# A change to a kernel

A Trainium2 kernel in raw Bass. Each change is traced through the code before it is run; then its result is given, and at the end why.

## The inputs

From the reference program:

~~~python
kernel_name = 'mk_prb_d2_jaxref_r8_b1c2cc'
~~~

The reference program's inputs, by name, type and shape:

~~~text
L0_attn_x: float32 [8, 256, 256]
L0_attn_W: float32 [256, 256]
L0_attn_lam_logit: float32 [4]
L0_attn_eta: float32 [4]
L0_attn_gamma: float32 [256]
L0_attn_beta: float32 [256]
L0_ffn_Wg: float32 [8, 256, 256]
L0_ffn_Wu: float32 [8, 256, 256]
L0_ffn_Wd: float32 [8, 256, 256]
L0_ffn_Ga: float32 [2, 256, 64]
L0_ffn_Gb: float32 [2, 64, 256]
L0_ffn_Ua: float32 [2, 256, 64]
L0_ffn_Ub: float32 [2, 64, 256]
L0_ffn_Da: float32 [2, 256, 64]
L0_ffn_Db: float32 [2, 64, 256]
L0_ffn_Wr: float32 [256, 8]
L0_ffn_temperature: float32 [1]
L1_attn_Wr: float32 [256, 256]
L1_attn_Wk: float32 [256, 256]
L1_attn_Wv: float32 [256, 256]
L1_attn_Wo: float32 [256, 256]
L1_attn_decay: float32 [256]
L1_attn_gn_weight: float32 [256]
L1_attn_gn_bias: float32 [256]
L1_ffn_gate_w: float32 [8, 256]
L1_ffn_expert_w: float32 [8, 256, 256]
L1_ffn_expert_b: float32 [8, 256]
~~~

## The kernel

This version passes the check below. Parts that the changes do not touch are left out, as marked.

~~~python
import math
from contextlib import ExitStack
import numpy as np
import concourse.bass as bass
from concourse import mybir
from concourse.alu_op_type import AluOpType as ALU
F32 = mybir.dt.float32
F32R = mybir.dt.float32r
I32 = mybir.dt.int32
U32 = mybir.dt.uint32
ACT = mybir.ActivationFunctionType
AX = mybir.AxisListType
P = 128
BATCH, TIME, D = 8, 256, 256
E = 8
RANK = 64
LORA = 6
KC = D // P
GB = 2
GT = GB * TIME
# ... lines 21 to 35 stand in the diff
BIAS_ROWS = (0, 32, 64)
# ... lines 37 to 43 left out
NAMES = [f"gate{ORDER[0]}", f"up{ORDER[0]}"]
# ... lines 45 to 48 left out
NAMES = NAMES[:-1] + ["r", "k", "v"] + NAMES[-1:] + [f"down{ORDER[E - 1]}", "o"] + [f"expert{_e}" for _e in range(E)]
WHERE = {name: n for n, name in enumerate(NAMES)}
# ... lines 51 to 53 left out
CHUNKS = ((0, 1), (1, 2), (2, 4), (4, 5), (5, 8), (8, 10), (10, 13), (13, 17), (17, 21), (21, 25), (25, 28),
# ... lines 55 to 66 left out
        self.eng, self.sem, self.count = eng, sem, 0
# ... lines 68 to 71 left out
def build(nc, x, weights, lora_gu, lora_down, small, bias, gamma_row, beta_row, sorted_rows, expert_rows, part, out):
    ctx = ExitStack()
    with ctx:
        def sb(name, shape, dt=F32):
            return ctx.enter_context(nc.sbuf_tensor(name, shape, dt))
        def sem(name):
            return ctx.enter_context(nc.semaphore(name))
        w_hi_at = (nc.sbuf_base + 31) // 32 * 32
        w_hi = sb("w_hi", [P, MATS, KC, D], F32R)
        w_lo_at = nc.sbuf_base
# ... lines 82 to 129 left out
        slots = sb("slots", [P, LAST * TILES, 2], U32)
# ... lines 131 to 144 left out
        owner_at = spent("up2")[0:1, 0, 128:160].bitcast(I32)
        rows_at = spent("up2")[0:1, 0, 160:192].bitcast(I32)
        def over(label, tile_at, name, count=1):
            return nc.alloc_sbuf_tensor_at(label, [P, count * KC * D], F32, offset=tile_at + WHERE[name] * KC * D * 4)
        stage = [over(f"stage_{n}", w_hi_at, n)[:, :].rearrange("p (i d) -> p i d", i=2)
                 for n in ("gate2", "up2", "gate3", "up3")]
        pieceT_hi = [w_hi[:, WHERE[n], :, :].rearrange("p k (i s) -> p k i s", i=2) for n in ("down2", "down3")]
        pieceT_lo = [w_lo[:, WHERE[n], :, :].rearrange("p k (i s) -> p k i s", i=2) for n in ("down2", "down3")]
        made = [over(f"made_{n}", tile_at, n)[:, :].rearrange("p (i d) -> p i d", i=2)
# ... lines 154 to 159 stand in the diff
        mv0 = sb("mv0", [P, TILES, 2])
# ... lines 161 to 200 left out
        GU = [G0, U0, G1, U1]
        DN = [D0, D1]
        MT = [M0, M1]
# ... lines 204 to 258 left out
        down_added = sem("down_added")
# ... lines 260 to 262 left out
        yT_lo_ready = sem("yT_lo_ready")
# ... lines 264 to 270 left out
        rkv_ps = sem("rkv_ps")
# ... lines 272 to 282 left out
        result_ready = sem("result_ready")
# ... lines 284 to 295 left out
        part_loaded = sem("part_loaded")
        ids_made = sem("ids_made")
        table_ready = sem("table_ready")
# ... lines 299 to 301 left out
        unit_lo_ready = sem("unit_lo_ready")
# ... lines 303 to 309 stand in the diff
            return tile[:, WHERE[name], k, cols]
        def load_x(eng, g, half):
            source = x[bass.ds(g * GT + half * 2 * P, 2 * P), :]
            eng.dma_start(rows[g % 2][:, 2 * half:2 * half + 2, :], source.rearrange("(t p) d -> p t d", p=P))\
                .then_inc(x_loaded[half], 16)
        def half_cols(h):
            return slice(h * TIME, (h + 1) * TIME)
# ... lines 317 to 323 left out
            return yT_lo if g < LAST else mid_lo[:, 1, :, :]
# ... lines 325 to 331 stand in the diff
        @block.sync
        def _(sp):
            def load_chunk(c):
                first, end = CHUNKS[c]
                sp.dma_start(w_raw[:, first:end, :], weights[:, first:end, :]).then_inc(chunk_loaded[c], 16)
            def load_gu(e):
                rows = slice(e * RANK, (e + 1) * RANK)
                sp.dma_start(gu_factors[rows, :, :], lora_gu[rows, :, :]).then_inc(lora_gu_loaded[e], 16)
            load_x(sp, 0, 0)
            for c in range(6):
                load_chunk(c)
            sp.dma_start(beta[:, :], beta_row[:, :].partition_broadcast(P)).then_inc(beta_loaded, 16)
# ... lines 344 to 346 left out
            sp.dma_start(down_factors[:, :, :], lora_down[:, :, :]).then_inc(lora_down_loaded, 16)
            sp.wait_ge(bias_made, 1)
            for row in BIAS_ROWS:
                sp.dma_start(bias_raw[row:row + E, :], bias[:, :]).then_inc(bias_loaded, 16)
            for c in range(7, len(CHUNKS)):
                load_chunk(c)
            sp.wait_ge(toep_made, 1)
            sp.dma_start(gamma[:, :], gamma_row[:, :].partition_broadcast(P)).then_inc(gamma_loaded, 16)
            for half in range(2):
                load_x(sp, 1, half)
            def clear(dram, zeros):
                for e in range(E + 1):
                    empty = dram[e * REGION:min((e + 1) * REGION, E * REGION + P), :].rearrange("(n p) d -> p n d", p=P)
                    sp.dma_start(empty, zeros.broadcast_to([P, empty.shape[1], D])).then_inc(cleared, 16)
            sp.wait_ge(zero_made, 1)
            clear(sorted_rows, weighted[0][:, 0:1, :])
            clear(expert_rows, weighted[0][:, 0:1, :])
            for g in range(2):
                for t in range(TILES):
                    sp.wait_ge(result_ready, at(g, TILES, t + 1))
                    sp.dma_start(part[g * GT + t * P:g * GT + (t + 1) * P, :], rows[g % 2][:, t, :])\
                        .then_inc(part_stored, 16)
                sp.wait_ge(part_stored, at(g, 16 * TILES, 16 * TILES))
                for half in range(2):
                    load_x(sp, g + 2, half)
            sp.wait_ge(table_ready, 1)
            _, at_row = nc.values_load_multi_w_load_instructions(
                rows_at[:, 0:PIECES], engines=[nc.sync.engine], min_val=0, max_val=E * REGION,
                skip_runtime_bounds_check_because="the table holds an expert's region and a block inside it")
            sp.wait_ge(scattered, at(LAST, 16 * 2 * TILES, 0))
            sp.wait_ge(gu_ps, at(LAST, 4 * E, 8))
            def load_unit(u):
                if u >= STAGES:
                    sp.wait_ge(unit_T_ps, u - STAGES + 1)
# ... lines 381 to 383 left out
            def store_unit(u):
                sp.wait_ge(unit_evicted, u + 1)
# ... lines 386 to 390 left out
            for u in range(UNITS):
                store_unit(u)
                if u + STAGES < UNITS:
                    load_unit(u + STAGES)
                if u == UNITS // 2:
                    sp.wait_ge(gu_ps, at(LAST, 4 * E, 20))
                    for g in range(2):
# ... lines 398 to 404 stand in the diff
        def _(pool):
# ... lines 406 to 438 left out
            pool.wait_ge(down_added, at(0, 2 * E, 2 * FIRST_BETA))
# ... lines 440 to 456 left out
            def scan_add(g):
                pool.wait_ge(gamma_loaded, 16)
                for t in range(TILES):
# ... lines 460 to 466 stand in the diff
                        .then_inc(scan_added, 1)
# ... lines 468 to 483 left out
            def scatter(g):
                pool.wait_ge(cleared, 16 * 2 * (E + 1))
                pool.wait_ge(slots_ready, g + 1)
                for t in range(TILES):
                    for j in range(2):
                        pool.wait_ge(weighted_ready, at(g, 2 * TILES, 2 * t + j + 1))
                        q = g * TILES + t
                        nc.gpsimd.indirect_dma_start(sorted_rows[:, :],
# ... lines 492 to 507 stand in the diff
                    add_beta(g + 1)
                if g == 0:
                    add_beta(1)
                if g < LAST:
                    count_chosen(g)
                    scatter(g)
                    if g == LAST - 1:
                        pool.wait_ge(gu_ps, at(LAST, 4 * E, 4))
# ... lines 516 to 531 stand in the diff
                n = WHERE[name]
# ... lines 533 to 536 left out
            def passes(out_ap, pairs, first=True, last=True):
                n = 0
                for a_hi, a_lo, b_hi, b_lo in pairs:
                    for a, b in ((a_hi, b_hi), (a_hi, b_lo), (a_lo, b_hi)):
                        ins = nc.tensor.matmul(out_ap, a, b, start=(first and n == 0),
# ... lines 542 to 602 left out
            def gate_up(g, e, chunks=range(KC)):
# ... lines 604 to 630 left out
            def project_rkv_half(g, h):
# ... lines 632 to 639 left out
            def transpose_y(g):
                for t in range(TILES):
                    pe.wait_ge(yn_ready, at(g, TILES, t + 1))
                    for k in range(KC):
                        ins = nc.tensor.transpose(MT[k][:, t * P:(t + 1) * P], ln[:, t, k * P:(k + 1) * P],
                                                  ident[:, :])
                        if t == TILES - 1:
                            ins.then_inc(yT_ps, 1)
# ... lines 648 to 657 left out
            def unit_transpose(u):
# ... lines 659 to 668 left out
            def unit_product(u, owners):
# ... lines 670 to 680 left out
            def project_rkv(g, c, tiles=WHOLE):
                cols = slice(tiles.start * P, tiles.stop * P)
                for name, bank in (("r", GU[2 * c]), ("k", GU[2 * c + 1]), ("v", DN[c])):
                    if c == 0:
                        need(name)
                    passes(bank[:, cols], [(w_at(w_hi, name, k, slice(c * P, (c + 1) * P)),
                                            w_at(w_lo, name, k, slice(c * P, (c + 1) * P)),
                                            yT_hi[:, k, cols], yT_lo[:, k, cols]) for k in range(KC)])\
                        .then_inc(rkv_ps, 1)
            def expert_pair(g, job):
                pair, t = job // TILES, job % TILES
# ... lines 692 to 697 left out
                elif job < 4:
                    pe.wait_ge(k_used if job % 2 else r_ready, at(g, KC, c + 1))
                elif job > 5:
                    pe.wait_ge(y_added, job - 5)
                cols = slice(t * P, (t + 1) * P)
                first = WHERE[f"expert{2 * pair}"]
# ... lines 704 to 707 left out
            def moments(g, step):
                pe.wait_ge(moments_ready, at(g, 2, step + 1))
                bank = late_banks(g)[1]
                src = mv_g[:, :, 0] if step == 0 else spread_g[:, :]
                nc.tensor.matmul(bank[:, 4 * step:4 * step + GB], mean_w, src, start=True, stop=True)\
                    .then_inc(moments_ps, 1)
            def transpose_gates(g):
                pe.wait_ge(gates_ready, at(g, 1, 1))
                if g < LAST:
                    pe.wait_ge(place_ready, g + 1)
                for t in range(TILES):
                    ins = nc.tensor.transpose(late_banks(g)[0][0:BIAS_K, t * P:(t + 1) * P], gates_wide[:, t, :],
                                              ident[:, :])
                ins.then_inc(gatesT_ps, 1)
# ... lines 722 to 735 left out
            for _ in range(WARMUPS):
# ... lines 737 to 740 left out
            gate_up(0, 0, [1])
            pe.wait_ge(routers_ready, 1)
            router(M0, 0, xT_hi, xT_lo, logit0_ps)
            def unit(u, owners):
# ... lines 745 to 768 stand in the diff
                        pe.wait_ge(logit0_ready, 1)
# ... lines 770 to 777 left out
                    if g == 0 and e == 4:
                        pe.wait_ge(lora_added, 4)
                        pe.wait_ge(lora_down_loaded, 16)
                        for i in (4, 5):
# ... lines 782 to 802 stand in the diff
                down(g, E - 1)
                if nxt is not None:
                    pe.wait_ge(silu_ready, at(g, 2 * E, 2 * E))
                    pe.wait_ge(mid_ready, at(g, 2 * E, 2 * E))
                    pe.wait_ge(xT_lo_ready, at(nxt, KC, KC))
                    gate_up(nxt, 0, [0])
                    pe.wait_ge(down_added, at(g, 2 * E, 2 * E - 1))
                    router(D0, 0, xT_hi, xT_lo, logit0_ps)
                    transpose_y(g)
                    gate_up(nxt, 0, [1])
                    logits(g)
                    pe.wait_ge(silu_ready, at(nxt, 2 * E, 2))
                    pe.wait_ge(mid_ready, at(nxt, 2 * E, 2))
                    pe.wait_ge(logit0_ready, at(nxt, 1, 1))
                    pe.wait_ge(down_added, at(g, 2 * E, 2 * E))
                    for c in range(KC):
# ... lines 819 to 842 stand in the diff
                        if job == 4:
                            transpose_gates(g)
                        if job == 5:
                            moments(g, 0)
                        if job == 7:
                            moments(g, 1)
# ... lines 849 to 852 left out
        def _(act):
# ... lines 854 to 863 left out
            def x_high(g):
                for k in range(KC):
                    act.wait_ge(xT_ps, at(g, KC, k + 1))
                    copy(xT_hi[:, k, :], MT[k][:, :]).then_inc(xT_hi_ready, 1)
            def z_high(g):
                for b in range(GB):
                    act.wait_ge(z_ps, at(g, GB, b + 1))
                    copy(z_hi[:, :, b, :], halves_of(MT[b])).then_inc(z_hi_ready, 1)
            def silu(g, e, c, mid_used=True):
# ... lines 873 to 875 left out
                nc.scalar.activation(mid[:, c, :], GU[2 * c][:, :], ACT.Silu).then_inc(silu_ready, 1)
            def mid_high(g, e, c):
                act.wait_ge(mid_ready, at(g, 2 * E, 2 * e + c + 1))
                copy(mid_hi[:, e % 2, c, :], mid[:, c, :]).then_inc(mid_hi_ready, 1)
# ... lines 880 to 882 left out
            def route_exp(g):
                act.wait_ge(route_dve, at(g, 1, 1))
                nc.scalar.activation(th_e[:, 0, :, :], dist[:, :, :], ACT.Tanh, scale=-1.0 / (2 * 0.1))\
                    .then_inc(route_act, 1)
                nc.scalar.activation(th_e[:, 1, :, :], dist[:, :, :], ACT.Tanh, scale=-1.0 / (2 * 0.3))\
                    .then_inc(route_act, 1)
            def scan_norm(g):
                act.wait_ge(scan_stats_ready, at(g, 1, 1))
                for t in range(TILES):
                    nc.scalar.activation(scan_part[:, t, :], MT[t % 2][:, (t // 2) * D:(t // 2 + 1) * D],
                                         ACT.Identity, scale=rstd_h[:, t:t + 1], bias=shift_h[:, t:t + 1])\
                        .then_inc(scan_normed, 1)
            def x_norm(g):
                act.wait_ge(x_shift_ready, at(g, 1, 1))
                for t in (2, 3):
                    nc.scalar.activation(ln[:, t, :], rows[g % 2][:, t, :], ACT.Identity, scale=rstd0[:, t:t + 1],
                                         bias=shift0[:, t:t + 1]).then_inc(xn_act_ready, 1)
# ... lines 900 to 924 left out
            def tanh_r_half(g, h):
                act.wait_ge(rkv_ps, at(g, 6, 3 * h + 1))
                act.wait_ge(att_out, at(g, KC, h))
                nc.scalar.activation(r_half[:, :], GU[2 * h][:, :], ACT.Tanh, scale=0.5).then_inc(r_ready, 1)
# ... lines 929 to 931 left out
            def weigh(g, tiles):
# ... lines 933 to 940 left out
            def gates_out(g):
                act.wait_ge(gatesT_ps, at(g, 1, 1))
                copy(gatesT[:, :], late_banks(g)[0][0:BIAS_K, :]).then_inc(gatesT_ready, 1)
# ... lines 944 to 952 left out
            def unit_high(u):
                act.wait_ge(unit_T_ps, u + 1)
                if u >= 2:
                    act.wait_ge(unit_ps, u - 1)
                n = len(UNIT_TILES[u])
                copy(pieceT_hi[u % 2][:, :, 0:n, :],
                     unit_banks(u)[0][:, :].rearrange("p (k i s) -> p k i s", k=KC, i=2)[:, :, 0:n, :])\
                    .then_inc(unit_hi_ready, 1)
            def unit_out(u):
                act.wait_ge(unit_ps, u + 1)
                if u >= RINGS:
                    act.wait_ge(made_stored[u % RINGS],
                                16 * sum(len(UNIT_TILES[n]) for n in range(u % RINGS, u, RINGS)))
                n = len(UNIT_TILES[u])
                copy(made[u % RINGS][:, 0:n, :], unit_banks(u)[1][:, 0:n * D].rearrange("p (i d) -> p i d", i=n))\
                    .then_inc(unit_evicted, 1)
            def unit(u):
                unit_high(u)
                if u:
# ... lines 972 to 1002 stand in the diff
                        z_high(g)
# ... lines 1004 to 1009 left out
                def y_high():
                    for k in range(KC):
                        act.wait_ge(yT_ps, at(g, KC, k + 1))
                        copy(yT_hi[:, k, :], MT[k][:, :]).then_inc(yT_hi_ready, 1)
                if nxt is not None:
                    x_high(nxt)
                    silu(nxt, 0, 0)
                    y_high()
                    mid_high(nxt, 0, 0)
# ... lines 1019 to 1041 stand in the diff
                        att_norm(g, c)
                    for c in range(KC):
                        att_high(g, c)
                    for t in range(TILES):
                        act.wait_ge(result_ready, at(g, TILES, t + 1))
# ... lines 1047 to 1051 left out
        def _(dve):
# ... lines 1053 to 1083 left out
            def x_stats(g):
                for t in range(TILES):
                    if t % 2 == 0:
                        dve.wait_ge(x_loaded[t // 2], at(g, 16, 16))
                    ins = v.bn_stats(stats0[:, t, :], rows[g % 2][:, t, :])
                return ins
            def x_norm(g, last_stats):
# ... lines 1091 to 1098 left out
            def x_low(g):
                for k in range(KC):
                    dve.wait_ge(xT_hi_ready, at(g, KC, k + 1))
                    low(xT_lo[:, k, :], MT[k][:, :], xT_hi[:, k, :]).then_inc(xT_lo_ready, 1)
# ... lines 1103 to 1137 left out
            def route_middle(g):
                dve.wait_ge(route_act, at(g, 3, 1))
                front(v.tensor_scalar(dist[:, :, :], th0[:, :, :], 0.5, 0.5 - CENTER, ALU.mult, ALU.add))
                v.scalar_tensor_tensor(dist[:, :, :], dist[:, :, :], -1.0, dist[:, :, :], ALU.mult, ALU.max)\
                    .then_inc(route_dve, 1)
            w, fall = th_e[:, 0, :, :], th_e[:, 1, :, :]
            def route_best(g):
# ... lines 1145 to 1155 left out
            def route_end(g):
# ... lines 1157 to 1181 left out
            def mid_low(g, e, chunks=range(KC)):
                for c in chunks:
                    dve.wait_ge(mid_hi_ready, at(g, 2 * E, 2 * e + c + 1))
                    low(mid_lo[:, e % 2, c, :], mid[:, c, :], mid_hi[:, e % 2, c, :]).then_inc(mid_lo_ready, 1)
            def down_add(g, e, halves=range(2)):
                if e == (0 if g else FIRST_BETA):
                    dve.wait_ge(beta_added, at(g, 1, 1))
                for t in [2 * h + i for h in halves for i in range(2)]:
                    if t % 2 == 0:
                        dve.wait_ge(down_ps, at(g, 2 * E, 2 * e + t // 2 + 1))
                    ins = v.scalar_tensor_tensor(rows[g % 2][:, t, :], DN[t // 2][:, (t % 2) * D:(t % 2 + 1) * D],
                                                 weight0[:, t, ORDER[e]:ORDER[e] + 1], rows[g % 2][:, t, :],
# ... lines 1194 to 1200 stand in the diff
                dve.wait_ge(rkv_ps, at(g, 6, 3 * h + 3))
# ... lines 1202 to 1207 stand in the diff
                                               att_late[:, c, h, :], 0.0, ALU.mult, ALU.add)
# ... lines 1209 to 1216 left out
            def y_add(g, h):
                down_add(g, E - 1, [h])
                dve.wait_ge(down_added, at(g, 2 * E, 2 * (E - 1) + h + 1))
                for t in (2 * h, 2 * h + 1):
                    ins = v.bn_stats(stats1[:, t, :], rows[g % 2][:, t, :])
                return ins
            def y_norm(g, last_stats):
                norm_end(back, last_stats, stats1, mv1, rstd1)
                for t in range(TILES):
                    v.tensor_scalar(ln[:, t, :], rows[g % 2][:, t, :], mv1[:, t, 0:1], rstd1[:, t:t + 1],
                                    ALU.subtract, ALU.mult).then_inc(yn_ready, 1)
            def y_low(g):
                for k in range(KC):
                    dve.wait_ge(yT_hi_ready, at(g, KC, k + 1))
                    low(yT_lo[:, k, :], MT[k][:, :], yT_hi[:, k, :]).then_inc(yT_lo_ready, 1)
# ... lines 1232 to 1239 left out
            def gates_end(g):
                dve.wait_ge(th1_ready, at(g, 1, 1))
                v.tensor_scalar(top_w[:, :, 0], th1[:, :], 0.5, 0.5, ALU.mult, ALU.add)
                back(v.tensor_scalar(top_w[:, :, 1], th1[:, :], -0.5, 0.5, ALU.mult, ALU.add))
                back(v.tensor_tensor(picked[:, :, :, :], hot[:, :, :, :],
                                     top_w[:, :, :].unsqueeze(3).broadcast_to([P, TILES, 2, E]), ALU.mult))
                back(v.tensor_tensor(gates[:, :, :], picked[:, :, 0, :], picked[:, :, 1, :], ALU.add))
            def weigh_rows(g):
                back(v.tensor_tensor(row_gain[:, :, :], top_w[:, :, :],
                                     rstd1[:, :].unsqueeze(2).broadcast_to([P, TILES, 2]), ALU.mult))
                v.scalar_tensor_tensor(row_shift[:, :, :], mv1[:, :, 0:1].broadcast_to([P, TILES, 2]), -1.0,
                                       row_gain[:, :, :], ALU.mult, ALU.mult).then_inc(row_gain_ready, 1)
            def find_places(g):
# ... lines 1253 to 1261 left out
                v.tensor_copy(slots[:, g * TILES:(g + 1) * TILES, :], slot_f[:, :, :]).then_inc(slots_ready, 1)
            def make_table():
# ... lines 1264 to 1282 left out
                v.tensor_scalar(owner_at, owner, float(WHERE["expert0"]), None, ALU.add).then_inc(table_ready, 1)
            def unit_low(u):
                dve.wait_ge(unit_hi_ready, u + 1)
                n = len(UNIT_TILES[u])
                if u >= 2:
                    dve.wait_ge(unit_ps, u - 1)
                low(pieceT_lo[u % 2][:, :, 0:n, :],
                    unit_banks(u)[0][:, :].rearrange("p (k i s) -> p k i s", k=KC, i=2)[:, :, 0:n, :],
                    pieceT_hi[u % 2][:, :, 0:n, :]).then_inc(unit_lo_ready, 1)
            def spread_gates(g):
# ... lines 1293 to 1295 left out
                    ins = v.tensor_copy(parts[:, :, n, :].bitcast(F32R), gates[:, :, :])
# ... lines 1297 to 1303 stand in the diff
                    .then_inc(k_used, 1)
                dve.wait_ge(rkv_ps, at(g, 6, 3 * c + 3))
# ... lines 1306 to 1311 stand in the diff
                                               att[:, c, b, :], 0.0, ALU.mult, ALU.add)
# ... lines 1313 to 1321 left out
            def moments_start(g):
                carry_wait()
                v.bn_aggr(mv_g[:, 0, :], stats_g[:, 0, :])
                v.bn_aggr(mv_g[:, 1, :], stats_g[:, 1, :]).then_inc(moments_ready, 1)
                dve.wait_ge(moments_ready, at(g, 2, 1))
            def moments_middle(g):
                dve.wait_ge(moments_ps, at(g, 2, 1))
                back(v.tensor_copy(mean_g[:, :], late_banks(g)[1][:, 0:GB]))
                back(v.tensor_tensor(spread_g[:, :], mv_g[:, :, 0], mean_g[:, :], ALU.subtract))
                back(v.tensor_tensor(spread_g[:, :], spread_g[:, :], spread_g[:, :], ALU.mult))
                v.tensor_tensor(spread_g[:, :], spread_g[:, :], mv_g[:, :, 1], ALU.add)\
                    .then_inc(moments_ready, 1)
            def moments_end(g):
# ... lines 1335 to 1342 left out
            def pair_add(g, job):
                pair, t = job // TILES, job % TILES
                dve.wait_ge(y_ps, job + 1)
# ... lines 1346 to 1352 left out
            def result(g):
# ... lines 1354 to 1357 left out
                for t in range(TILES):
                    if t % 2 == 0:
                        dve.wait_ge(proj_ps, at(g, 2, t // 2 + 1))
# ... lines 1361 to 1366 stand in the diff
                    dve.wait_ge(const_made, 5)
                    setup(v.tensor_scalar(lam[:, 0, :], lam[:, 0, :], 0.5, 0.5, ALU.mult, ALU.add))
                unit, run = carry_gain[:, 0, :], carry_gain[:, 1, :]
                for k in scans:
                    setup(v.tensor_tensor_scan(run, lam[:, 0, k:k + 1].broadcast_to([P, TIME]), unit, 0.0,
                                               ALU.mult, ALU.add))
                    setup(v.scalar_tensor_tensor(gamma[:, :], run, lam[:, 1, k:k + 1],
                                                 gamma[:, :] if k else unit, ALU.mult, ALU.add))
# ... lines 1375 to 1416 left out
            mid_low(0, 0)
            route_start(0, M0)
            mid_mul(0, 1, [0])
            route_middle(0)
            route_best(0)
# ... lines 1422 to 1463 stand in the diff
                        make_carry_gain(e // 3)
                if nxt is not None:
                    x_low(nxt)
                    y_add(g, 0)
                    y_norm(g, y_add(g, 1))
                    mid_mul(nxt, 0, [0])
                    y_low(g)
                    route_start(nxt)
# ... lines 1472 to 1502 stand in the diff
                        if job == 3:
# ... lines 1504 to 1510 stand in the diff
           L0_ffn_Wu, L0_ffn_Wd, L0_ffn_Ga, L0_ffn_Gb, L0_ffn_Ua, L0_ffn_Ub, L0_ffn_Da, L0_ffn_Db, L0_ffn_Wr,
# ... lines 1512 to 1550 left out
    sorted_rows, expert_rows = [nc.dram_tensor(n, (E * REGION + P, D), F32).ap() for n in ("sorted_rows", "expert_rows")]
# ... lines 1552 to 1555 left out
~~~

## The check

Each version is built for the chip and then run in the instruction-level simulator with its race detector on. The run must end, and the outputs must be finite and agree with the reference within bounds. A version can fail by a data race, a semaphore race, a deadlock, NaN or inf, wrong values, a read of memory that it has not written, or a refusal by the build. The simulator fills memory that was never written with NaN and refuses most reads of bytes that still belong to an earlier tile. The race detector takes semaphore waits and drains, with what follows from them, as order. Queue order serves between TensorE's matmuls and transposes, except in the row-tile case below; on another engine it does not order a compute instruction's write after an earlier compute instruction's read, whatever the distance. It also counts as data races, when nothing orders them, two engines on one PSUM bank and 32-partition quadrant, reads included; two matmuls from different row tiles of one tiling mode into one bank and quadrant; and two Pool instructions in which different Q7 cores both read or both write the same 16 partitions, the cores being counted from each operand's start partition. A wait on an engine's compute instruction covers its earlier compute instructions. Most reads of SBUF or PSUM bytes last written under another tensor's name are refused, padding included.

## Change 1, to the kernel above

~~~diff
--- before.py
+++ after.py
@@ -21,15 +21,15 @@
 TILES = GT // P
 GROUPS = BATCH // GB
 LAST = GROUPS - 1
-SCAN_AT = (5, 4, 4, 4)
-NORM_AT = (4, 5, 5, 5)
+SCAN_AT = (5, 5, 5, 5)
+NORM_AT = (4, 6, 6, 6)
 REGION = LAST * GT
 PIECES = 2 * LAST * GT // P + E - 1
 UNITS = (PIECES + 1) // 2
 UNIT_TILES = [range(2 * u, min(2 * u + 2, PIECES)) for u in range(UNITS)]
 STAGES = 4
 RINGS = 4
-LATE_UNITS = 4
+WIDE_UNITS = range(4, 9)
 SCANS = 4
 PAIRS = E // 2
 JOBS = PAIRS * TILES
@@ -154,6 +154,9 @@
                 for tile_at, n in ((w_lo_at, "gate3"), (w_lo_at, "up3"), (w_hi_at, "gate4"), (w_hi_at, "up4"))]
         sums_of = [over(f"sums_{n}", w_hi_at, n, 2)[:, :].rearrange("p (t d) -> p t d", t=TILES) for n in ("gate5", "gate6")]
         sums_of.append(rows[(LAST - 1) % 2][:, :, :])
+        fetched = [[over(f"fetched_{n}", tile_at, n, 2)[:, :].rearrange("p (t d) -> p t d", t=TILES) for n in pair]
+                   for tile_at, pair in ((w_lo_at, ("gate5", "gate6")), (w_lo_at, ("gate7", "gate4")),
+                                         (w_hi_at, ("gate7", "r")))]
         att = ln[:, :, :].rearrange("p (c b) t -> p c b t", c=KC)
         att_late = ln[:, :, :].rearrange("p (b c) t -> p c b t", c=KC)
         stats0 = sb("stats0", [P, TILES, 6])
@@ -303,7 +306,9 @@
         unit_ps = sem("unit_ps")
         unit_evicted = sem("unit_evicted")
         made_stored = [sem(f"made_stored{n}") for n in range(RINGS)]
-        summed = [sem(f"summed{n}") for n in range(LAST * TILES)]
+        fetched_rows = [sem(f"fetched_rows{n}") for n in range(LAST * TILES)]
+        first_added = sem("first_added")
+        summed = sem("summed")
         def at(g, per, n):
             return g * per + n
         def w_at(tile, name, k, cols=slice(0, D)):
@@ -325,7 +330,7 @@
         def late_banks(g):
             return MT if g < LAST else DN
         def unit_banks(u):
-            return MT if u < UNITS - LATE_UNITS else GU[2:4]
+            return (GU[2 + u % 2], DN[(u + 1) % 2]) if u in WIDE_UNITS else MT
         def halves_of(bank):
             return bank[:, :].rearrange("p (n d) -> p n d", n=2)
         block = ctx.enter_context(nc.Block())
@@ -398,7 +403,7 @@
                         sp.dma_start(sums_of[g], part[g * GT:(g + 1) * GT, :].rearrange("(t p) d -> p t d", p=P))\
                             .then_inc(part_loaded, 16)
             for n in range(LAST * TILES):
-                sp.wait_ge(summed[n], 32)
+                sp.wait_ge(summed, n // 2 + 1)
                 sp.dma_start(out[n * P:(n + 1) * P, :], sums_of[n // TILES][:, n % TILES, :]).then_inc(stored, 16)
             sp.wait_ge(stored, 16 * TILES * GROUPS)
         @block.gpsimd
@@ -460,7 +465,7 @@
                     pool.wait_ge(scan_normed, at(g, TILES, t + 1))
                     nc.gpsimd.tensor_tensor(scan_part[:, t, :], scan_part[:, t, :], gamma[:, :], ALU.mult)\
                         .then_inc(scan_scaled, 1)
-                pool.wait_ge(down_added, at(g, 2 * E, 2 * (SCAN_AT[g] + (g > 0)) + 2))
+                pool.wait_ge(down_added, at(g, 2 * E, 2 * SCAN_AT[g] + 2))
                 for t in range(TILES):
                     pool.wait_ge(scan_scaled, at(g, TILES, t + 1))
                     nc.gpsimd.tensor_tensor(rows[g % 2][:, t, :], rows[g % 2][:, t, :], scan_part[:, t, :], ALU.add)\
@@ -492,16 +497,9 @@
                                                      bass.IndirectOffsetOnAxis(slots[:, q, j:j + 1], 0),
                                                      weighted[j][:, t, :], None).then_inc(scattered, 16)
             def gather(n, j):
-                if j == 0:
-                    if n < 2 * TILES:
-                        pool.wait_ge(part_loaded, 16 * 2)
-                    else:
-                        pool.wait_ge(result_ready, at(LAST - 1, TILES, n % TILES + 1))
-                else:
-                    pool.wait_ge(summed[n], 16)
-                nc.gpsimd.indirect_dma_start(sums_of[n // TILES][:, n % TILES, :], None, expert_rows[:, :],
-                                             bass.IndirectOffsetOnAxis(slots[:, n, j:j + 1], 0),
-                                             compute_op=ALU.add).then_inc(summed[n], 16)
+                nc.gpsimd.indirect_dma_start(fetched[n // TILES][j][:, n % TILES, :], None, expert_rows[:, :],
+                                             bass.IndirectOffsetOnAxis(slots[:, n, j:j + 1], 0))\
+                    .then_inc(fetched_rows[n], 16)
             for g in range(GROUPS):
                 scan_add(g)
                 if 0 < g < LAST:
@@ -516,16 +514,16 @@
                         nc.gpsimd.iota(tile_id, pattern=[[1, 32]], base=0, channel_multiplier=0,
                                        allow_small_or_imprecise_dtypes=True).then_inc(ids_made, 1)
                     att_low(g)
-                    if g == 0:
+                    if g == 1:
                         split_low(FIRST_MATS, MATS)
             for n in range(RINGS):
                 pool.wait_ge(made_stored[n], 16 * sum(len(UNIT_TILES[u]) for u in range(UNITS) if u % RINGS == n))
+            pool.wait_ge(rkv_ps, at(LAST, 6, 1))
             for n in range(LAST * TILES):
-                gather(n, 0)
-            for n in range(LAST * TILES):
-                if n == 4:
+                if n == 8:
                     att_low(LAST)
-                gather(n, 1)
+                for j in range(2):
+                    gather(n, j)
         @block.tensor
         def _(pe):
             def need(name):
@@ -745,24 +743,26 @@
                 unit_transpose(u)
                 if u:
                     unit_product(u - 1, owners)
+            def load_owners(first, end):
+                pe.wait_ge(table_ready, 1)
+                _, some = nc.values_load_multi_w_load_instructions(
+                    owner_at[:, first:end], engines=[nc.tensor.engine], min_val=WHERE["expert0"],
+                    max_val=WHERE["expert0"] + E - 1,
+                    skip_runtime_bounds_check_because="the table holds the number of one of the experts")
+                return list(some)
             def group(g, nxt):
+                owners = []
                 for e in range(1, E):
-                    if g == LAST and e == 6:
+                    gate_up(g, e, [0])
+                    if g == LAST and e == E - 1:
                         need(f"expert{E - 1}")
-                        pe.wait_ge(table_ready, 1)
                         pe.wait_ge(scan_normed, at(g, TILES, TILES))
-                        _, owners = nc.values_load_multi_w_load_instructions(
-                            owner_at[:, 0:PIECES], engines=[nc.tensor.engine], min_val=WHERE["expert0"],
-                            max_val=WHERE["expert0"] + E - 1,
-                            skip_runtime_bounds_check_because="the table holds the number of one of the experts")
-                    gate_up(g, e, [0])
-                    if g and e == 2:
-                        moments(g - 1, 1)
-                    if g == LAST and e >= 6:
-                        unit(4 * (e - 6), owners)
+                        unit(0, owners)
+                    if g == LAST and 4 <= e < 8:
+                        owners += load_owners(8 * (e - 4), min(8 * (e - 3), PIECES))
                     gate_up(g, e, [1])
-                    if g == LAST and e >= 6:
-                        unit(4 * (e - 6) + 1, owners)
+                    if g == LAST and e == E - 1:
+                        unit(1, owners)
                     if e == SCAN_AT[g] + 1:
                         scan(g)
                     if g == 0 and e == 2:
@@ -782,21 +782,22 @@
                             lora(i)
                     if e == 1:
                         pe.wait_ge(logit0_ready, at(g, 1, 1))
-                    if g and e == 2:
-                        transpose_gates(g - 1)
                     if g and e == 3:
+                        moments(g - 1, 0)
+                    if g and e == 5:
                         project_o(g - 1)
                     down(g, e - 1)
-                    if g and e == 1:
-                        moments(g - 1, 0)
+                    if g and e == 3:
+                        moments(g - 1, 1)
+                        transpose_gates(g - 1)
                     if e == SCAN_AT[g]:
                         pe.wait_ge(lora_added, LORA)
                         if g:
                             pe.wait_ge(result_ready, at(g - 1, TILES, TILES))
                         scan_input(g)
-                    if g == LAST and e >= 6:
-                        unit(4 * (e - 6) + 2, owners)
-                        unit(4 * (e - 6) + 3, owners)
+                    if g == LAST and e == E - 1:
+                        unit(2, owners)
+                        unit(3, owners)
                     if e == E - 1 and nxt is not None:
                         pe.wait_ge(scan_normed, at(g, TILES, TILES))
                         transpose_x(nxt)
@@ -819,24 +820,29 @@
                         project_rkv(g, c)
                     rank(g)
                 else:
-                    early = UNITS - LATE_UNITS
-                    for u in range(8, early):
-                        unit(u, owners)
-                    unit_product(early - 1, owners)
-                    pe.wait_ge(unit_evicted, early)
-                    transpose_y(g)
                     pe.wait_ge(silu_ready, at(g, 2 * E, 2 * E))
                     pe.wait_ge(mid_ready, at(g, 2 * E, 2 * E))
-                    for u in range(early, UNITS):
-                        unit_transpose(u)
-                        if u > early:
-                            unit_product(u - 1, owners)
+                    unit_transpose(4)
+                    unit_product(3, owners)
+                    unit_transpose(5)
+                    pe.wait_ge(down_added, at(g, 2 * E, 2 * E))
+                    unit_product(4, owners)
+                    unit(6, owners)
+                    transpose_y(g)
+                    unit(7, owners)
+                    unit(8, owners)
+                    unit_product(8, owners)
+                    pe.wait_ge(yT_lo_ready, at(g, KC, KC))
+                    project_rkv_half(g, 0)
+                    unit_transpose(9)
+                    pe.wait_ge(unit_evicted, 9)
+                    project_rkv_half(g, 1)
+                    unit_product(9, owners)
+                    unit_transpose(10)
+                    for u in range(11, UNITS):
+                        unit(u, owners)
                     unit_product(UNITS - 1, owners)
-                    pe.wait_ge(yT_lo_ready, at(g, KC, KC))
-                    pe.wait_ge(down_added, at(g, 2 * E, 2 * E))
-                    project_rkv_half(g, 0)
                     pe.wait_ge(unit_evicted, UNITS)
-                    project_rkv_half(g, 1)
                     logits(g)
                     for job in range(JOBS):
                         expert_pair(g, job)
@@ -972,31 +978,31 @@
                     unit_out(u - 1)
             def group(g, nxt):
                 for e in range(1 if g else 2, E):
-                    if e == SCAN_AT[g] + 2 and g < LAST:
+                    if e == SCAN_AT[g] + 2:
                         scan_norm(g)
                     silu(g, e, 0)
-                    if g == LAST and e >= 6:
-                        unit(4 * (e - 6))
+                    if g == LAST and e == E - 1:
+                        unit(0)
                     if g and e == 3:
+                        weigh(g - 1, (2, 3))
+                    if g and e == 4:
                         att_norm(g - 1, 0)
                         att_high(g - 1, 0)
                     silu(g, e, 1)
-                    if g == LAST and e >= 6:
-                        unit(4 * (e - 6) + 1)
+                    if g == LAST and e == E - 1:
+                        unit(1)
+                    for c in range(KC):
+                        mid_high(g, e, c)
+                    if g and e == 2:
+                        weigh(g - 1, (0, 1))
                     if g and e == 3:
+                        gates_out(g - 1)
+                    if g and e == 4:
                         att_norm(g - 1, 1)
                         att_high(g - 1, 1)
-                    for c in range(KC):
-                        mid_high(g, e, c)
-                    if g == LAST and e >= 6:
-                        unit(4 * (e - 6) + 2)
-                        unit(4 * (e - 6) + 3)
-                    if g == LAST and e == SCAN_AT[g] + 1:
-                        scan_norm(g)
-                    if g and e == 1:
-                        weigh(g - 1, range(TILES))
-                    if g and e == 2:
-                        gates_out(g - 1)
+                    if g == LAST and e == E - 1:
+                        unit(2)
+                        unit(3)
                     if e == NORM_AT[g] + 1 and nxt is not None:
                         x_norm(nxt)
                     if e == SCAN_AT[g]:
@@ -1019,23 +1025,25 @@
                     route_start(nxt)
                     silu(nxt, 0, 1)
                     mid_high(nxt, 0, 1)
+                    route_exp(nxt)
                     tanh_r_half(g, 0)
                     tanh_gap(g)
-                    route_exp(nxt)
                     tanh_r_half(g, 1)
                 else:
-                    early = UNITS - LATE_UNITS
-                    for u in range(8, early):
+                    for u in range(4, 7):
                         unit(u)
-                    unit_out(early - 1)
                     y_high()
-                    for u in range(early, UNITS):
-                        unit_high(u)
-                        if u > early:
-                            unit_out(u - 1)
+                    unit(7)
+                    unit(8)
+                    unit_out(8)
+                    tanh_r_half(g, 0)
+                    unit_high(9)
+                    unit_out(9)
+                    tanh_r_half(g, 1)
+                    unit_high(10)
+                    for u in range(11, UNITS):
+                        unit(u)
                     unit_out(UNITS - 1)
-                    tanh_r_half(g, 0)
-                    tanh_r_half(g, 1)
                     tanh_gap(g)
                     gates_out(g)
                     for c in range(KC):
@@ -1194,7 +1202,7 @@
                                                  ALU.mult, ALU.add)
                     if t % 2:
                         ins.then_inc(down_added, 1)
-            def attention_half(g, h):
+            def attention_half_start(g, h):
                 dve.wait_ge(rkv_ps, at(g, 6, 3 * h + 2))
                 v.tensor_tensor(att_late[:, :, h, :], GU[2 * h + 1][:, :].rearrange("p (c t) -> p c t", c=KC),
                                 carry_gain[:, :, :], ALU.mult).then_inc(k_used, 1)
@@ -1202,6 +1210,7 @@
                 dve.wait_ge(k_used, at(g, KC, h + 1))
                 v.tensor_tensor(att_late[:, :, h, :], att_late[:, :, h, :],
                                 DN[h][:, :].rearrange("p (c t) -> p c t", c=KC), ALU.mult).then_inc(v_used, 1)
+            def attention_half_end(g, h):
                 dve.wait_ge(v_used, at(g, KC, h + 1))
                 for c in range(KC):
                     ins = v.tensor_tensor_scan(att_late[:, c, h, :], decay[:, c:c + 1].broadcast_to([P, TIME]),
@@ -1297,7 +1306,7 @@
                 back(ins)
                 low(parts[:, :, 2, :].bitcast(F32R), gates[:, :, :], parts[:, :, 2, :].bitcast(F32R))\
                     .then_inc(gates_ready, 1)
-            def attention(g, c):
+            def attention_start(g, c):
                 dve.wait_ge(rkv_ps, at(g, 6, 3 * c + 2))
                 v.tensor_tensor(att[:, c, :, :], GU[2 * c + 1][:, :].rearrange("p (b t) -> p b t", b=GB),
                                 carry_gain[:, c, :].unsqueeze(1).broadcast_to([P, GB, TIME]), ALU.mult)\
@@ -1306,6 +1315,7 @@
                 dve.wait_ge(k_used, at(g, KC, c + 1))
                 v.tensor_tensor(att[:, c, :, :], att[:, c, :, :],
                                 DN[c][:, :].rearrange("p (b t) -> p b t", b=GB), ALU.mult).then_inc(v_used, 1)
+            def attention_end(g, c):
                 dve.wait_ge(v_used, at(g, KC, c + 1))
                 for b in range(GB):
                     ins = v.tensor_tensor_scan(att[:, c, b, :], decay[:, c:c + 1].broadcast_to([P, TIME]),
@@ -1361,6 +1371,18 @@
                     v.tensor_tensor(rows[g % 2][:, t, :], rows[g % 2][:, t, :],
                                     late_banks(g)[t // 2][:, (t % 2) * D:(t % 2 + 1) * D], ALU.add)\
                         .then_inc(result_ready, 1)
+            def add_fetched(n):
+                for i in range(2):
+                    dve.wait_ge(fetched_rows[n + i], 16 * 2)
+                if n < 2 * TILES:
+                    dve.wait_ge(part_loaded, 16 * 2)
+                else:
+                    dve.wait_ge(result_ready, at(LAST - 1, TILES, TILES))
+                total, (one, two) = sums_of[n // TILES], fetched[n // TILES]
+                pair = slice(n % TILES, n % TILES + 2)
+                v.tensor_tensor(one[:, pair, :], one[:, pair, :], two[:, pair, :], ALU.add).then_inc(first_added, 1)
+                dve.wait_ge(first_added, n // 2 + 1)
+                v.tensor_tensor(total[:, pair, :], total[:, pair, :], one[:, pair, :], ALU.add).then_inc(summed, 1)
             def make_scan_matrix(scans):
                 if 0 in scans:
                     dve.wait_ge(lam_tanh, 1)
@@ -1422,42 +1444,51 @@
             mid_mul(0, 1, [1])
             def group(g, nxt, first=False):
                 for e in range(1, E):
+                    late = g == LAST and e == E - 1
                     if g == LAST and e == 3:
                         make_table()
                     if not (first and e == 1):
                         mid_mul(g, e, [0])
-                        if g == LAST and e >= 6:
-                            unit_low(4 * (e - 6))
+                        if late:
+                            unit_low(0)
                         if first and e in (3, 4, 5):
                             add_lora(2 * e - 6)
                             add_lora(2 * e - 5)
-                        if e == NORM_AT[g] and nxt is not None:
+                        if first and e == NORM_AT[g]:
                             stats = x_stats(nxt)
                         if g and e == 2:
-                            moments_end(g - 1)
+                            gates_end(g - 1)
+                            weigh_rows(g - 1)
+                            find_places(g - 1)
                         mid_mul(g, e, [1])
-                        if g == LAST and e >= 6:
-                            unit_low(4 * (e - 6) + 1)
-                    mid_low(g, e)
+                        if late:
+                            unit_low(1)
                     if g and e == 1:
-                        route_best(g)
-                        moments_middle(g - 1)
-                    if e == 1:
                         route_end(g)
                     if g and e == 3:
-                        result(g - 1)
+                        moments_middle(g - 1)
+                    mid_low(g, e)
+                    if first and e == 1:
+                        route_end(g)
+                    if g and e == 3:
+                        spread_gates(g - 1)
                     if e == SCAN_AT[g] + 1:
                         scan_stats(g)
-                    if e == SCAN_AT[g] + (3 if g else 2):
+                    if e == SCAN_AT[g] + 2:
                         dve.wait_ge(scan_added, at(g, TILES, TILES))
+                    if g and e == 5:
+                        result(g - 1)
                     down_add(g, e - 1)
-                    if g and e == 1:
-                        spread_gates(g - 1)
-                    if g == LAST and e >= 6:
-                        unit_low(4 * (e - 6) + 2)
-                        unit_low(4 * (e - 6) + 3)
+                    if g and e == 2:
+                        attention_end(g - 1, 1)
+                        moments_start(g - 1)
+                    if g and e == 3:
+                        moments_end(g - 1)
+                    if late:
+                        unit_low(2)
+                        unit_low(3)
                     if e == NORM_AT[g] and nxt is not None:
-                        x_norm(nxt, stats)
+                        x_norm(nxt, stats if first else x_stats(nxt))
                     if e == SCAN_AT[g]:
                         z_low(g)
                     if first and e in (2, 5):
@@ -1472,31 +1503,34 @@
                     mid_low(nxt, 0, [0])
                     mid_mul(nxt, 0, [1])
                     mid_low(nxt, 0, [1])
+                    route_middle(nxt)
                     gates_start(g)
-                    route_middle(nxt)
-                    attention(g, 0)
-                    gates_end(g)
-                    weigh_rows(g)
-                    find_places(g)
-                    attention(g, 1)
+                    attention_start(g, 0)
+                    attention_end(g, 0)
+                    attention_start(g, 1)
+                    route_best(nxt)
+                else:
+                    y_add(g, 0)
+                    stats = y_add(g, 1)
+                    unit_low(4)
+                    y_norm(g, stats)
+                    unit_low(5)
+                    unit_low(6)
+                    y_low(g)
+                    unit_low(7)
+                    unit_low(8)
+                    attention_half_start(g, 0)
+                    unit_low(9)
+                    attention_half_end(g, 0)
+                    attention_half_start(g, 1)
+                    unit_low(10)
+                    unit_low(11)
+                    attention_half_end(g, 1)
+                    for u in range(12, UNITS):
+                        unit_low(u)
                     moments_start(g)
-                else:
-                    early = UNITS - LATE_UNITS
-                    y_add(g, 0)
-                    unit_low(8)
-                    stats = y_add(g, 1)
-                    unit_low(9)
-                    y_norm(g, stats)
-                    for u in range(10, early):
-                        unit_low(u)
-                    y_low(g)
-                    for u in range(early, UNITS):
-                        unit_low(u)
-                    for h in range(2):
-                        attention_half(g, h)
                     gates_start(g)
                     gates_end(g)
-                    moments_start(g)
                     spread_gates(g)
                     for job in range(JOBS):
                         pair_add(g, job)
@@ -1504,7 +1538,11 @@
                             moments_middle(g)
                         if job == 5:
                             moments_end(g)
+                        if job in (8, 9, 11, 13):
+                            add_fetched((0, 2, None, 4, None, 6)[job - 8])
                     result(g)
+                    for n in range(2 * TILES, LAST * TILES, 2):
+                        add_fetched(n)
             for g in range(GROUPS):
                 group(g, g + 1 if g < LAST else None, first=g == 0)
 def kernel(L0_attn_x, L0_attn_W, L0_attn_lam_logit, L0_attn_eta, L0_attn_gamma, L0_attn_beta, L0_ffn_Wg,
~~~

### Trace

1. Hunks in order.
 - Constants: `SCAN_AT` becomes 5 everywhere, `NORM_AT` (4,6,6,6), and `LATE_UNITS` becomes `WIDE_UNITS = range(4, 9)`.
 - `fetched`: six overlays on w_lo gate5, gate6, gate7, gate4 and w_hi gate7, r, two matrices each.
 - Semaphores: `fetched_rows[12]`, `first_added`, one `summed`.
 - `unit_banks`: units 4..8 use GU[2 + u%2] and DN[(u+1)%2], the others MT.
 - SP: waits `summed` at n//2+1.
 - Pool: a single scan wait value, plain gathers into `fetched`, `split_low` moved to g=1, a wait on `rkv_ps`.
 - PE: owners loaded in pieces; units begin at e=7; moments, gates and project_o move to e=3 and 5; new last-group order.
 - ACT: `weigh` split, `att_norm` at e=4, `scan_norm` at e=7, units reordered.
 - DVE: attention split into start and end, gate work moved to e=2, result to e=5, `add_fetched` added.

2. Sizes. PIECES = 2*3*512//128+7 = 31 and UNITS = 16. `load_owners` takes 0:8, 8:16, 16:24 and 24:31 at e=4..7. At e=7 `unit(0, owners)` comes before the last load, but u=0 has no product; `unit(1)` needs owners 0 and 1. All 31 exist before the later units.

3. Table. Can `make_table` at e=3 starve? Pool issues the iota after `scatter(2)`, which needs the second `weigh(2, (2, 3))`; ACT runs that after `silu(3, 0)`. The silu needs PE's first chunk of e=3 and DVE work of e=2, all issued before `make_table`. `weigh_rows` and `find_places` ran at e=2. There is no cycle.

4. Scan. Pool waits `2 * SCAN_AT[g] + 2` = 12, met by `down_add(5)` in DVE's e=6. DVE waits for `scan_added` at e=7 before `down_add(6)`. ACT's `scan_norm` opens e=7, and `scan_stats` is in DVE's e=6, behind PE's scan in its e=6. In the last group PE waits for `scan_normed` before `unit(0)` overwrites MT. The chain is consistent.

5. Norm of the next x. `x_stats(nxt)` at e=6 needs x reloaded after `part_stored`, which needs `result(g-1)`, done in DVE's e=5. ln still holds attention until then; `x_norm` writes it after `result`, whose `proj_ps` wait follows project_o and so att_low. ACT's half is behind `x_shift_ready`. The first group keeps its stats at e=4, where the variable is set.

6. Late work of g-1 in group g. At e=2 DVE does gates_end, weigh_rows, find_places, then `attention_end(g-1, 1)` and `moments_start`. At e=3 PE issues moments step 0 before `down(2)`, and DVE's `moments_middle` follows mid_mul(3). PE's step 1 waits for the second `moments_ready`, and `transpose_gates` waits for `gates_ready`, which spread_gates raises after mid_low(3). Could rank(g-1) need gates_end, now behind PE's own e=2? gates_end raises nothing outside `back`, and the visible cross-engine increments nearby are `row_gain_ready` and `slots_ready`. The body of rank is left out.

7. Is MT overwritten before find_places has read it? The next MT write is moments at e=3, which waits for `moments_ready`, raised after find_places on DVE; `transpose_gates` also waits for `place_ready`. project_o at e=5 follows att_norm, att_high and att_low, which follow moments_end. scan_input waits for all of `result_ready`.

8. ACT at the end of a group: `route_exp(nxt)` needs route_middle, now before gates_start on DVE. `tanh_r_half(g, 1)` needs one `att_out`, given by `attention_end(g, 0)`. `attention_start(g, 1)` consumes k and v; r is in SBUF. Whether route_best shares scratch with the gates, now that it runs between gates_start and gates_end, stands in left-out lines.

9. rows of g-1: weigh reads them at e=2 and 3, result rewrites them at e=5. DVE's mid_mul(4) follows `silu_ready` of e=4, behind both weighs on ACT.

10. Last group, banks. `unit_transpose(4)` into G1 follows waits on `silu_ready` and `mid_ready` at 2E. `unit_product(4)` writes D1 after `down_added` reaches 2E; y_add on DVE supplies this before `unit_low(4)`. Units 5, 6, 7, 8 use U1/D0, G1/D1, U1/D0, G1/D1. The single-bank scheme for MT already needs a per-unit handshake; its lines in unit_transpose and unit_product are left out.

11. `transpose_y` sits after `unit(6)`, whose product(5) is behind the earlier products. ACT and DVE order: unit_out(5), y_high; unit_low(6), y_low; then units 7 and 8. PE waits for `yT_lo_ready` before `project_rkv_half(g, 0)`, which takes G0, U0, D0; D0's unit 7 is read out before unit 8's output under that handshake. Half 1 takes G1, U1, D1 after `unit_evicted` 9, so unit 8 is out. Unit 9 returns to MT after yT is consumed.

12. Deadlock between halves? ACT: tanh 0, high 9, out 9, tanh 1. DVE: start 0, low 9, end 0, start 1, low 10, low 11, end 1. out 9 needs product 9, behind rkv half 1, which needs only eviction 9. tanh 1 needs end 0. low 11 needs PE's `unit(11)`, which needs low 10. Everything progresses.

13. `fetched` bytes. n=0..7 write w_lo gate4..gate7 pairs after `rkv_ps` at(LAST,6,1), a PE compute instruction later than every gate_up; a wait on it covers the engine's earlier compute instructions. made uses w_lo gate3, up3 and w_hi gate4, up4, so there is no overlap. w_hi "r" plus "k" is still read by half 1: is the wait for one increment too early? Tiles 8..11 alone go there, and `n == 8` runs `att_low(LAST)` first, behind attention over both halves. That closes it.

14. `f"fetched_{n}"` gives "fetched_gate7" twice, at w_lo and w_hi. Is a repeated label refused? The Trainium skill does not say, so the verdict cannot rest on it; it remains a risk.

15. `add_fetched`: each `fetched_rows[n]` receives 2*16 and is waited at 32, the full count that the Trainium skill's DMA page requires. Calls run n = 0, 2, 4, 6 at jobs 8, 9, 11, 13, then 8, 10; `first_added` and `summed` reach n//2+1 in that order. The in-place sum is awaited before it is read. SP's wait for tiles n and n+1 is the same pair count. Gathers 0..7 precede att_low on Pool and need no job, so DVE's wait at job 8 ends.

16. `split_low` at g=1 finishes in group 2's time. `need("expert7")` is in group 3. If FIRST_MATS reached down to "o", project_o(0) would hang; its value is left out, and the name order puts the experts last.

17. No printed line yields a fault. The riskiest new access is the gather into w_hi "r"/"k", closed by `att_low(LAST)` at n == 8. Residual doubt lies in the repeated label, hidden scratch and FIRST_MATS. The forecast is a pass.

Verdict before the run: it passes the check (chance of passing: 64 in 100).

### Result

The version passed the check. It also gave the right result on a Trainium2 chip.

## Why change 1 passed

A near version deadlocked:

~~~text
DeadlockException: Deadlock detected!
simulate(): machine quiescent with 40 timeline(s) still parked — deadlock:
  core 0 I-133: parked on SemWait { wait: SyncWait { sync_type: semaphore, id: 191, ant_name: Some("result_ready"), wait_mode: sem_ge_imm, wait_value: Some(5), wait_reg: None }, receive_overhead_ns: 0 }
  core 0 I-2100: parked on SemWait { wait: SyncWait { sync_type: semaphore, id: 167, ant_name: Some("down_added"), wait_mode: sem_ge_imm, wait_value: Some(29), wait_reg: None }, receive_overhead_ns: 29 }
~~~

From that version to this one:

~~~diff
--- before.py
+++ after.py
@@ -466,5 +466,5 @@
                     nc.gpsimd.tensor_tensor(scan_part[:, t, :], scan_part[:, t, :], gamma[:, :], ALU.mult)\
                         .then_inc(scan_scaled, 1)
-                pool.wait_ge(down_added, at(g, 2 * E, 2 * (SCAN_AT[g] + (g > 0)) + 2))
+                pool.wait_ge(down_added, at(g, 2 * E, 2 * SCAN_AT[g] + 2))
                 for t in range(TILES):
                     pool.wait_ge(scan_scaled, at(g, TILES, t + 1))
~~~

The easiest place to break was the handshake between Pool's `scan_add` and DVE. The change sets `SCAN_AT` to 5 and makes DVE wait for `scan_added` at `SCAN_AT[g] + 2`, iteration 7, before `down_add(g, 6)`. Pool now waits for `2 * SCAN_AT[g] + 2` = 12 halves, which `down_add(g, 5)` supplies in iteration 6, so both waits can end.

The near version kept `2 * (SCAN_AT[g] + (g > 0)) + 2`. Group 0 still gets 12. Group 1 gets 14, a total of 30, while DVE has supplied only 16 + 12 = 28. The next increment comes from `down_add(1, 6)`, behind DVE's wait for Pool's `scan_added`: a cycle. The message fits. A wait for `down_added` 29 is parked one above 28, and `result_ready` 5 is group 1's first result tile. The message does not show Pool's or DVE's own wait; that pair follows from the code.

The old kernel was safe with the same Pool line, because `SCAN_AT` was 4 for g > 0 (Pool 12) and DVE waited at `SCAN_AT[g] + 3`, also iteration 7. The deciding rule comes from the code: a wait must not need an increment queued behind the waiter's own answer.

The trace in hindsight. The forecast was right. Step 4 decided it: it set Pool's 12 against `down_add(5)` in iteration 6 and DVE's wait before `down_add(6)`, the very order the near version breaks. Step 17 named the gather into w_hi "r"/"k" as the riskiest access; the near run tests the scan wait instead. Steps 8, 10, 11 and 16 rested on left-out lines (scratch of `route_best`, the per-unit bank handshake, `FIRST_MATS`). Step 13's closing line, `att_low(LAST)`, has its body left out too. The result settles these doubts for this version, and step 14's: the label "fetched_gate7" used twice is accepted.

To carry over. When a change moves one engine's wait to another loop iteration, recompute the counts both engines wait for in the first and the later groups, and check that each needed increment is issued before the wait that depends on it.
